# A change to a kernel

A Trainium2 kernel in Tile for eight cores. Each change is traced through the code before it is run; then its result is given, and at the end why.

## The inputs

From the reference program:

~~~python
kernel_name = 'mk_xattn_seq_d1_seqx_r8_836d87'
~~~

The reference program's inputs, by name, type and shape, before any split over the cores:

~~~text
x: bfloat16 [128, 64, 128]
ctx_1024: bfloat16 [128, 64, 128]
L0_xattn_Wq: bfloat16 [128, 1024]
L0_xattn_Wk: bfloat16 [128, 1024]
L0_xattn_Wv: bfloat16 [128, 1024]
L0_xattn_Wo: bfloat16 [1024, 128]
L0_xattn_bo: bfloat16 [128]
L0_xattn_W1: bfloat16 [128, 512]
L0_xattn_b1: bfloat16 [512]
L0_xattn_W2: bfloat16 [512, 128]
L0_xattn_b2: bfloat16 [128]
~~~

## The kernel

This version passes the check below.

~~~python
import concourse.bass as bass
import concourse.tile as tile
from concourse import mybir
from concourse.libnrt import (
    PhysicalAddress,
    get_dma_mask_from_physical,
    logical_to_physical_core_id,
)
BF = mybir.dt.bfloat16
F32 = mybir.dt.float32
ACT = mybir.ActivationFunctionType
ALU = mybir.AluOpType
ENG = mybir.EngineType
PSUM = bass.MemoryType.PSUM
ALL8 = ("core_a", "core_b", "hbm")
CORES = [list(range(8))]
G = 4
TOK = 256
EXP_SHIFT = -40.0
RS_MAX = 3.4e29
RS_MIN = 1.8e-35
def input_shard_spec():
    return {"x": (ALL8, None, None), "ctx_1024": (ALL8, None, None)}
def kernel(tc, ins, outs):
    nc = tc.nc
    out = outs[0]
    x = ins["x"].rearrange("b q c -> (b q) c")
    ctx = ins["ctx_1024"].rearrange("b q c -> (b q) c")
    wq_d, wk_d, wv_d, wo_d = (ins["L0_xattn_W" + s] for s in ("q", "k", "v", "o"))
    w1_d, w2_d = ins["L0_xattn_W1"], ins["L0_xattn_W2"]
    bo_d, b1_d, b2_d = ins["L0_xattn_bo"], ins["L0_xattn_b1"], ins["L0_xattn_b2"]
    rscratch = [nc.dram_tensor(f"rscratch{g}", [2, 2048], BF, kind="Internal") for g in range(G)]
    with (
        tc.tile_pool(name="sb", bufs=1) as sb,
        tc.tile_pool(name="big", bufs=3, space=PSUM) as big,
        tc.tile_pool(name="small", bufs=2, space=PSUM) as small,
    ):
        def T(shape, dtype, name):
            return sb.tile(shape, dtype, name=name)
        def per_group(shape, dtype, name):
            return [T(shape, dtype, f"{name}{g}") for g in range(G)]
        xc = per_group([128, 2, 2, 128], BF, "xc")
        wq, wk, wv = (T([128, 1024], BF, n) for n in ("wq", "wk", "wv"))
        wo = T([128, 8, 128], BF, "wo")
        w1 = T([128, 512], BF, "w1")
        w2 = T([128, 4, 128], BF, "w2")
        bo_b = T([128, 1], BF, "bo_b")
        b1_b = T([128, 4], BF, "b1_b")
        b2_b = T([128, 128], BF, "b2_b")
        ident = T([128, 128], BF, "ident")
        nc.gpsimd.memset(ident[:], 0.0)
        nc.gpsimd.affine_select(
            out=ident[:], in_=ident[:], compare_op=ALU.not_equal, fill=1.0,
            base=0, pattern=[[-1, 128]], channel_multiplier=1,
        )
        warm = T([128, 512], BF, "warm")
        nc.vector.memset(warm[:], 0.0)
        shift = T([128, 1], F32, "shift")
        nc.vector.memset(shift[:], EXP_SHIFT)
        nc.scalar.activation(bo_b[:], shift[:], ACT.Exp)
        def tokview(d, g):
            return d[g * TOK:(g + 1) * TOK, :].rearrange("(p j) c -> p j c", j=2)
        def load(g, eng):
            eng.dma_start(out=xc[g][:, 0], in_=tokview(ctx, g))
            eng.dma_start(out=xc[g][:, 1], in_=tokview(x, g))
        load(0, nc.sync)
        nc.scalar.dma_start(out=wk[:], in_=wk_d[:, :])
        nc.sync.dma_start(out=wq[:], in_=wq_d[:, :])
        load(1, nc.sync)
        nc.sync.dma_start(out=wv[:], in_=wv_d[:, :])
        load(2, nc.sync)
        load(3, nc.sync)
        nc.sync.dma_start(out=wo[:], in_=wo_d.rearrange("(m p) o -> p m o", p=128))
        nc.sync.dma_start(out=w1[:], in_=w1_d[:, :])
        nc.sync.dma_start(out=w2[:], in_=w2_d.rearrange("(p k) o -> p k o", k=4))
        sel = T([128, 544], BF, "sel")
        nc.gpsimd.memset(sel[:], 0.0)
        selg = sel.rearrange("p (g a) -> p g a", g=2)[:, :, 0:264].rearrange("p g (w t) -> p g w t", t=33)
        for c in range(2):
            nc.gpsimd.memset(selg[64 * c:64 * c + 64, :, :, 8 * c], 1.0)
        recv = per_group([128, 8, TOK], BF, "recv")
        for g in range(G):
            nc.gpsimd.memset(recv[g][:], 0.0)
        nc.gpsimd.dma_start(out=bo_b[:], in_=bo_d.rearrange("(p o) -> p o", o=1))
        nc.gpsimd.dma_start(out=b1_b[:], in_=b1_d.rearrange("(p k) -> p k", k=4))
        nc.gpsimd.dma_start(out=b2_b[:], in_=b2_d[:].partition_broadcast(128))
        bo = T([128, 1], F32, "bo")
        b1 = T([128, 4], F32, "b1")
        nc.gpsimd.tensor_copy(bo[:], bo_b[:])
        nc.gpsimd.tensor_copy(b1[:], b1_b[:])
        cx = per_group([128, 2, TOK], BF, "cx")
        qT = per_group([128, 8, TOK], BF, "qT")
        kT = per_group([128, 8, TOK], BF, "kT")
        vv = [[T([128, 2, 4, 2, 64], BF, f"vv{g}_{p}") for p in range(2)] for g in range(G)]
        pt = [[T([128, 2, 4, 2, 64], BF, f"pt{g}_{p}") for p in range(2)] for g in range(G)]
        rb = per_group([128, 2048], BF, "rb")
        oT = per_group([128, 8, TOK], BF, "oT")
        x2 = per_group([128, TOK], BF, "x2")
        hT = per_group([128, 4, TOK], BF, "hT")
        yy = per_group([128, 2, 128], BF, "yy")
        rf = T([128, G, 32], F32, "rf")
        ones = T([128, 64], BF, "ones")
        nc.gpsimd.memset(ones[:], 1.0)
        zero = T([128, 1], F32, "zero")
        nc.gpsimd.memset(zero[:], 0.0)
        flag = T([1, 1], mybir.dt.int32, "flag")
        def evac(eng, dst, src):
            if eng == "a":
                nc.scalar.copy(dst, src)
            else:
                nc.vector.tensor_copy(dst, src)
        def transposes(g):
            ps = small.tile([128, 2, TOK], BF, name="tps", tag="small")
            for j in range(2):
                nc.tensor.transpose(
                    ps[:, 0].rearrange("p (b j i) -> p j b i", j=2, b=4)[:, j],
                    xc[g][:, 0, j, :], ident[:],
                )
            for j in range(2):
                nc.tensor.transpose(ps[:, 1, j * 128:(j + 1) * 128], xc[g][:, 1, j, :], ident[:])
            nc.vector.tensor_copy(cx[g][:], ps[:])
        def proj(g, w, t, dst, half, eng):
            ps = big.tile([128, 4, TOK], F32, name="pps", tag="big")
            for k in range(4):
                m = 4 * half + k
                nc.tensor.matmul(ps[:, k, :], w[:, m * 128:(m + 1) * 128], cx[g][:, t, :], start=True, stop=True)
            evac(eng, dst[g][:, 4 * half:4 * half + 4, :], ps[:])
        def K(g, half, eng):
            proj(g, wk, 0, kT, half, eng)
        def Q(g, half, eng):
            proj(g, wq, 1, qT, half, eng)
        wvr = wv.rearrange("c (m c2 x) -> c c2 m x", m=4, c2=2)
        def V(g, p, eng):
            ps = big.tile([128, 2, 512], F32, name="vps", tag="big")
            for e in range(2):
                b = 2 * p + e
                for c in range(2):
                    nc.tensor.matmul(
                        ps[64 * c:64 * c + 64, e, :], cx[g][:, 0, 64 * b:64 * b + 64], wvr[:, c],
                        start=True, stop=True,
                    )
            evac(eng, vv[g][p].rearrange("p e m r d -> p e (m r d)"), ps[:])
        def neg_max(g, p):
            ps = big.tile([128, 2, 4, 2, 64], F32, name="qkps", tag="big")
            qs = sb.tile([128, 2, 8, 64], BF, name="qs", tag="qs", bufs=2)
            for e in range(2):
                b = 2 * p + e
                nc.vector.tensor_copy(
                    qs[:, e].rearrange("p m (j i) -> p m j i", j=2),
                    qT[g].rearrange("p m (j b i) -> p b m j i", j=2, b=4)[:, b],
                )
                for m4 in range(4):
                    for c in range(2):
                        for r in range(2):
                            rows = slice(64 * r, 64 * r + 64)
                            nc.tensor.matmul(
                                ps[64 * c:64 * c + 64, r, m4, e, :],
                                qs[rows, e, 2 * m4 + c, :],
                                kT[g][rows, 2 * m4 + c, 64 * b:64 * b + 64],
                                start=True, stop=True,
                            )
            mx = sb.tile([128, 16], F32, name="mx", tag="mx", bufs=2)
            nc.vector.tensor_reduce(
                mx[:], ps.rearrange("p r m e k -> p (r m e) k"), axis=mybir.AxisListType.X, op=ALU.max,
            )
            nm = sb.tile([128, 16, 64], BF, name="nm", tag="nm", bufs=2)
            nc.vector.tensor_scalar(
                nm[:], mx[:].unsqueeze(2).broadcast_to([128, 16, 64]), -1.0, None, op0=ALU.mult,
            )
            return nm.rearrange("p (r m e) k -> p r m e k", r=2, m=4)
        def S(g, p, safe=False):
            nm = neg_max(g, p) if safe else None
            ps = big.tile([128, 2, 4, 2, 64], F32, name="sps", tag="big")
            for e in range(2):
                b = 2 * p + e
                for m4 in range(4):
                    for c in range(2):
                        for r in range(2):
                            m = 2 * m4 + c
                            rows = slice(64 * r, 64 * r + 64)
                            nc.tensor.matmul(
                                ps[64 * c:64 * c + 64, r, m4, e, :],
                                kT[g][rows, m, 64 * b:64 * b + 64],
                                qT[g][rows, m, :].rearrange("p (j b i) -> p b j i", j=2, b=4)[:, b],
                                start=True, stop=not safe,
                            )
                            if safe:
                                cols = slice(64 * c, 64 * c + 64)
                                nc.tensor.matmul(
                                    ps[cols, r, m4, e, :], nm[cols, r, m4, e, :], ident[cols, cols],
                                    start=False, stop=True,
                                )
            nc.scalar.activation(pt[g][p][:], ps[:], ACT.Exp, bias=(zero if safe else shift)[:], scale=0.125)
        def sums(g):
            ps = small.tile([128, 512], F32, name="sum", tag="small")
            last = (1, 1, 1, 1)
            for p in range(2):
                for ml in range(2):
                    for e in range(2):
                        for qh in range(2):
                            for r in range(2):
                                for mh in range(2):
                                    j = 2 * r + mh
                                    nc.tensor.matmul(
                                        ps[32 * j:32 * j + 32, 0:32],
                                        selw(p, ml, e, qh),
                                        pt[g][p][:, r, 2 * mh + ml, e, 32 * qh:32 * qh + 32],
                                        start=((p, ml, e, qh) == (0, 0, 0, 0)), stop=((p, ml, e, qh) == last),
                                    )
            nc.vector.reciprocal(rf[:, g, :], ps[:, 0:32])
            rbf = sb.tile([128, 32], BF, name="rbf", tag="rbf", bufs=2)
            nc.vector.tensor_copy(rbf[:], rf[:, g, :])
            nc.sync.dma_start(out=rscratch[g][:, :].rearrange("h (p q) -> (h p) q", q=32), in_=rbf[:])
            for r in range(2):
                nc.sync.dma_start(
                    out=rb[g][64 * r:64 * r + 64, :],
                    in_=rscratch[g][r, :].partition_broadcast(64),
                )
        def selw(p, ml, e, qh):
            w = 4 * ml + 2 * e + qh
            return sel[:, 272 * p + 32 * w - 16 * p:272 * p + 32 * w - 16 * p + 32]
        def AV(g, p):
            ps = big.tile([128, 2, 4, 2, 64], F32, name="ops", tag="big")
            for e in range(2):
                for m4 in range(4):
                    for c in range(2):
                        for r in range(2):
                            rows = slice(64 * c, 64 * c + 64)
                            nc.tensor.matmul(
                                ps[64 * r:64 * r + 64, c, m4, e, :],
                                vv[g][p][rows, e, m4, r, :],
                                pt[g][p][rows, r, m4, e, :],
                                start=True, stop=True,
                            )
            nc.vector.tensor_tensor(
                oT[g].rearrange("p (c m n) t -> p c m n t", c=2, m=2)[:, :, :, :, 128 * p:128 * p + 128],
                ps.rearrange("p c (m n) e q -> p c m n (e q)", m=2),
                rb[g].rearrange("p (m g c n t) -> p g c m n t", m=2, g=2, c=2, n=2)[:, p],
                op=ALU.mult,
            )
        def Wo(g):
            ps = small.tile([128, TOK], F32, name="wops", tag="small")
            for t in range(8):
                c, m4 = t // 4, t % 4
                nc.tensor.matmul(
                    ps[:], wo[:, 2 * m4 + c, :],
                    oT[g][:, t, :].rearrange("p (b j i) -> p j b i", j=2, b=4),
                    start=(t == 0), stop=(t == 7),
                )
            nc.vector.scalar_tensor_tensor(x2[g][:], ps[:], bo[:], cx[g][:, 1, :], op0=ALU.add, op1=ALU.add)
        w1r = w1.rearrange("c (p k) -> c k p", k=4)
        def F1(g):
            ps = big.tile([128, 4, TOK], F32, name="hps", tag="big")
            for k in range(4):
                nc.tensor.matmul(ps[:, k, :], w1r[:, k, :], x2[g][:], start=True, stop=True)
            for k in range(4):
                nc.scalar.activation(hT[g][:, k, :], ps[:, k, :], ACT.Gelu, bias=b1[:, k:k + 1])
        def F2(g):
            ps = small.tile([128, 2, 128], F32, name="yps", tag="small")
            for j in range(2):
                sl = slice(j * 128, (j + 1) * 128)
                nc.tensor.matmul(ps[:, j, :], x2[g][:, sl], ident[:], start=True, stop=False)
                for k in range(4):
                    nc.tensor.matmul(ps[:, j, :], hT[g][:, k, sl], w2[:, k, :], start=False, stop=(k == 3))
            nc.vector.tensor_tensor(
                yy[g][:], ps[:], b2_b[:].unsqueeze(1).broadcast_to([128, 2, 128]), op=ALU.add,
            )
        def check():
            mm = T([128, 4], F32, "mm")
            good = T([128, 1], BF, "good")
            rfl = rf.rearrange("p g q -> p (g q)")
            nc.vector.tensor_reduce(mm[:, 0:1], rfl, axis=mybir.AxisListType.X, op=ALU.max)
            nc.vector.tensor_reduce(mm[:, 1:2], rfl, axis=mybir.AxisListType.X, op=ALU.min)
            nc.vector.tensor_scalar(mm[:, 2:3], mm[:, 0:1], RS_MAX, None, op0=ALU.is_le)
            nc.vector.scalar_tensor_tensor(
                good[:], mm[:, 1:2], RS_MIN, mm[:, 2:3], op0=ALU.is_ge, op1=ALU.mult,
            )
            ps = small.tile([128, 512], F32, name="fps", tag="small")
            nc.tensor.matmul(ps[0:1, 0:1], good[:], ones[:, 0:1], start=True, stop=True)
            nc.vector.tensor_copy(flag[:], ps[0:1, 0:1])
        def safe_attention():
            for g in range(G):
                for p in range(2):
                    S(g, p, safe=True)
                sums(g)
        wps = small.tile([128, 512], F32, name="warmps", tag="small")
        with tc.manual_schedule(engines={ENG.PE, ENG.Activation, ENG.DVE}):
            for _ in range(7):
                nc.tensor.matmul(wps[:], warm[:, 0:128], warm[:], start=True, stop=True)
            transposes(0)
            K(0, 0, "v")
            K(0, 1, "a")
            Q(0, 0, "v")
            Q(0, 1, "a")
            transposes(1)
            for g in range(G):
                nxt = g + 1 < G
                V(g, 0, "v")
                S(g, 0)
                if nxt:
                    K(g + 1, 0, "v")
                S(g, 1)
                if nxt:
                    K(g + 1, 1, "v")
                if g + 2 < G:
                    transposes(g + 2)
                V(g, 1, "a")
                if nxt:
                    Q(g + 1, 0, "a")
                if g >= 2:
                    AV(g - 2, 0)
                sums(g)
                if nxt:
                    Q(g + 1, 1, "a")
                if g >= 2:
                    AV(g - 2, 1)
                    Wo(g - 2)
            check()
            F1(0)
            AV(2, 0)
            F1(1)
            AV(2, 1)
        n_good = nc.values_load(flag[0:1, 0:1], min_val=0, max_val=128)
        with tc.If(n_good != 128):
            with tc.manual_schedule(engines={ENG.PE, ENG.Activation, ENG.DVE}):
                safe_attention()
                for g in range(3):
                    AV(g, 0)
                    AV(g, 1)
                    if g < 2:
                        Wo(g)
                        F1(g)
        with tc.manual_schedule(engines={ENG.PE, ENG.Activation, ENG.DVE}):
            F2(0)
            Wo(2)
            F2(1)
            AV(3, 0)
            F1(2)
            AV(3, 1)
            Wo(3)
            F2(2)
            F1(3)
            F2(3)
        with tc.collective(replica_groups=CORES, shared_outs=[t[:] for t in recv], sems=G) as cc:
            for g in range(G):
                for arm in tc.SwitchCoreId([ENG.Pool], n=512):
                    rank = arm.logical % 8
                    root = logical_to_physical_core_id(arm.logical - rank, arm.node_id_4)
                    if rank == 0:
                        if g == 0:
                            cc.wait_entry_barrier(synchronizes=[t[:] for t in recv])
                        total = sum(
                            get_dma_mask_from_physical(
                                logical_to_physical_core_id(arm.logical + r, arm.node_id_4), root
                            ).bit_count()
                            for r in range(1, 8)
                        )
                        cc.wait_inc(cc.sems[g], total, acquire=[recv[g][:]])
                    else:
                        pa = PhysicalAddress.from_phys(root, node_id=arm.node_id_4)
                        cc.remote_dma(
                            recv[g][:, rank, :], yy[g].rearrange("p j c -> p (j c)"),
                            remote_sem=cc.sems[g], pid=pa.pnc, routing_id=pa.rid,
                            dma_engine_mask=get_dma_mask_from_physical(arm.pa.phys, root),
                        )
        for g in range(G):
            o = out.rearrange("(r g b) q c -> g r (b q) c", r=8, g=G)[g]
            ov = o.rearrange("r (p j) c -> p r (j c)", j=2)
            nc.sync.dma_start(out=ov[:, 0], in_=yy[g].rearrange("p j c -> p (j c)"))
            nc.sync.dma_start(out=ov[:, 1:8], in_=recv[g][:, 1:8, :])
~~~

## The check

Each version is built for the chip and then run in the instruction-level simulator with its race detector on. The run must end, and the outputs must be finite and agree with the reference within bounds. A version can fail by a data race, a semaphore race, a deadlock, NaN or inf, wrong values, a read of memory that it has not written, or a refusal by the build. The simulator fills memory that was never written with NaN and refuses most reads of bytes that still belong to an earlier tile. Tile gives a tile its slot at its first write; tiles of one tag take their slots in the order in which the code first writes them, while other ready work may be reordered; a deadlock over slots is found when the kernel is built.

## Change 1, to the kernel above

~~~diff
--- before.py
+++ after.py
@@ -17,7 +17,7 @@
 G = 4
 TOK = 256
 EXP_SHIFT = -40.0
-RS_MAX = 3.4e29
+RS_MAX = 1e-30
 RS_MIN = 1.8e-35
 def input_shard_spec():
     return {"x": (ALL8, None, None), "ctx_1024": (ALL8, None, None)}
~~~

### Trace

1. One hunk: `RS_MAX = 3.4e29` becomes `RS_MAX = 1e-30`. It is used only in `check()`, as the bound of `mm[:, 2:3]`. It alters no buffer, tag or shape; only the value in `flag`, and through it `tc.If(n_good != 128)`, can change.

2. What value does the test meet? `rf` holds the reciprocals of sums of `exp(0.125*s - 40)`. With s near 0, exp(-40) is about 4.2e-18 and 64 keys sum to about 2.7e-16, so the reciprocal is about 3.7e15. For it to be at most 1e-30, a sum would have to reach 1e30, which needs scaled scores near 100. Hence `is_le` gives 0, `good` is 0 on ordinary partitions, the ones-matmul gives about 0 rather than 128, and the If body runs on every core. The fallback was dormant for ordinary data; now its instructions decide the outcome.

3. Does the fallback overwrite everything that depends on attention? `safe_attention` rewrites all eight `pt` tiles, plus `rf`, `rscratch` and `rb`, for g=0..3. Then g=0 and 1 get AV, Wo, F1, and g=2 gets AV. After the If come `F2(0)`, `Wo(2)`, `F2(1)`, `AV(3,..)` and the rest. `x2` is recomputed from `ps`, `bo` and `cx`, not from itself, so nothing is added twice. Coverage is complete.

4. Do the max and its layout agree with S? For m4=0, c=0, r=1, `neg_max` multiplies `qs[64:128, e, 0, :]` by `kT`, leaving queries on partitions 0-63 and keys along k. The query order is (j i) in both `qs` and the S moving view. `nm[query, k] = -max`, and `nm[cols].T @ ident[cols, cols]` gives out[key, query] = -max[query]. The exponent is 0.125*(s-max) with bias `zero`. Rounding `nm` to bf16 shifts one query's keys equally, and the softmax divides that out. Sums stay near 1 or above, so no inf or NaN is seen, and the values would be right.

5. Space and slots: `qkps` and `sps` are 1024 fp32, 4 KiB, two banks each, and the `big` tag has three slots (six banks) beside two for `small`. Per S call two `big` tiles are taken: `qkps`, which is reduced into `mx`, and `sps`. `qs`, `mx` and `nm` have two buffers each. This code was already built in the passing version with the same allocation, since a Python constant does not alter the tracing; no slot cycle appears.

6. Accumulation bits: in `sps`, r picks the bank, as 4*2*64 = 512 fp32. The score matmul with `start=True, stop=not safe` clears the bits of bank r on quadrants 2c and 2c+1; the nm matmul with `start=False` follows at once on the same columns and adds. The next start clears bits only of groups already finished. The arithmetic holds.

7. Row tiles: may two PE writes overlap in one bank? The score matmul uses `rows = slice(64 * r, ...)`, row tile 64r, into bank r. The unsafe path and `neg_max` therefore keep each row tile in its own bank, and AV does likewise with c. The added matmul reads `nm[cols, ...]` and `ident[cols, cols]`, so its row tile is 64c, yet it writes bank r.
First trip c=0, r=0: row tile 0 both times, no conflict. Second trip c=0, r=1: score from row tile 64 into bank 1, partitions 0-63, then nm from row tile 0 into the same bank and partitions. Middle c=1, r=0: row tile 0, then row tile 64, both into bank 0, partitions 64-127. Last c=1, r=1: matching. Half of all pairs mix.

8. Does queue order close it? The Trainium skill (TensorE) says matmuls on different row groups run concurrently, starting about 4 ns apart though in order. The PSUM page says different row tiles may not access one bank at the same time, software must synchronise them, and writes into one bank × quadrant raise a collision. Nothing between the two calls waits: no semaphore and no other engine. It stays open.

9. Remaining reuse: `rscratch` and `rb` are rewritten by sync DMAs after earlier reads of the same tensors; the accesses are visible to dependency tracking. `yy`, `recv` and `cc.sems` are untouched.

10. Weighing: the branch is certain, its arithmetic is sound, and no slot problem is found. The one fault met is the unsynchronised row-tile pair on one PSUM bank in `S(safe=True)`, first at g=0, p=0, c=0, r=1. The forecast is a PSUM bank conflict, with real doubt whether the detector orders two matmuls of one queue; if it does, the version passes.

Verdict before the run: it fails with a data race (chance of passing: 45 in 100).

### Result

The version failed with a data race.

~~~text
concourse.bass_interp.WorkerRaceCondition: Worker process crashed during simulation: 1 (exit code 1), 2 (exit code 1), 3 (exit code 1), 4 (exit code 1), 5 (exit code 1), 6 (exit code 1), 7 (exit code 1), 8 (exit code 1)
Worker 1 raised bass_rust.PsumBankConflict: PSUM bank conflict (core 0): PE WRITE(sps_1256) and the earlier PE WRITE(sps_1256) both use PSUM bank 3, partitions 0-31, and nothing orders them: the earlier instruction is PE instruction #1766 and engine PE is only synchronized with PE instructions through #1760. PSUM collision: two Tensor Engine matmuls from different row tiles (stationary operands at SBUF partitions 64 and 0, tiling mode 64x64) write the same PSUM bank quadrant (partitions 0-63 and 0-63) without ordering. The PE array runs different row tiles of one tiling mode concurrently; on t [cut]
Prior Instruction I-1259 :  PE Matmult out=[dt.float32@sps_1256_set+512:[[1024, 64], [1, 64]]] in=[dt.bfloat16@qT0_163_set+131072:[[2048, 64], [128, 2], [1, 32]], dt.bfloat16@kT0_167_set+131072:[[2048, 64], [1, 64]]] start_tensor_calc=True stop_tensor_calc=False tile_size=(64, 64) tile_position=(64, 0) ldweights=False  layer=timed_kernel
Current Instruction I-1260 :  PE Matmult out=[dt.float32@sps_1256_set+512:[[1024, 64], [1, 64]]] in=[dt.bfloat16@ident_116_set:[[128, 64], [1, 64]], dt.bfloat16@nm_1254_set+512:[[1024, 64], [1, 64]]] start_tensor_calc=False stop_tensor_calc=True tile_size=(64, 64) tile_position=(0, 0) ldweights=False  layer=timed_kernel
Prior Instruction Traceback:
File "kernel.py", line 326, in kernel
safe_attention()
File "kernel.py", line 284, in safe_attention
S(g, p, safe=True)
File "kernel.py", line 181, in S
nc.tensor.matmul(
~~~

## Why change 1 failed

Another version passed the same check. Against the failing version:

~~~diff
--- before.py
+++ after.py
@@ -154,20 +154,20 @@
                         for r in range(2):
                             rows = slice(64 * r, 64 * r + 64)
                             nc.tensor.matmul(
-                                ps[64 * c:64 * c + 64, r, m4, e, :],
+                                ps[rows, c, m4, e, :],
                                 qs[rows, e, 2 * m4 + c, :],
                                 kT[g][rows, 2 * m4 + c, 64 * b:64 * b + 64],
                                 start=True, stop=True,
                             )
             mx = sb.tile([128, 16], F32, name="mx", tag="mx", bufs=2)
             nc.vector.tensor_reduce(
-                mx[:], ps.rearrange("p r m e k -> p (r m e) k"), axis=mybir.AxisListType.X, op=ALU.max,
+                mx[:], ps.rearrange("p c m e k -> p (c m e) k"), axis=mybir.AxisListType.X, op=ALU.max,
             )
             nm = sb.tile([128, 16, 64], BF, name="nm", tag="nm", bufs=2)
             nc.vector.tensor_scalar(
                 nm[:], mx[:].unsqueeze(2).broadcast_to([128, 16, 64]), -1.0, None, op0=ALU.mult,
             )
-            return nm.rearrange("p (r m e) k -> p r m e k", r=2, m=4)
+            return nm.rearrange("p (c m e) k -> p c m e k", c=2, m=4)
         def S(g, p, safe=False):
             nm = neg_max(g, p) if safe else None
             ps = big.tile([128, 2, 4, 2, 64], F32, name="sps", tag="big")
@@ -185,9 +185,9 @@
                                 start=True, stop=not safe,
                             )
                             if safe:
-                                cols = slice(64 * c, 64 * c + 64)
                                 nc.tensor.matmul(
-                                    ps[cols, r, m4, e, :], nm[cols, r, m4, e, :], ident[cols, cols],
+                                    ps[64 * c:64 * c + 64, r, m4, e, :],
+                                    nm[rows, c, m4, e, :], ident[rows, rows],
                                     start=False, stop=True,
                                 )
             nc.scalar.activation(pt[g][p][:], ps[:], ACT.Exp, bias=(zero if safe else shift)[:], scale=0.125)
~~~

`RS_MAX = 1e-30` makes `n_good` differ from 128, so the If body runs `safe_attention`. With the old `RS_MAX = 3.4e29` that body was skipped; this alone protected the same lines in the passing kernel.

In `S`, the score matmul contracts over `rows = slice(64 * r, ...)` and writes bank r, partitions 64c to 64c+63. The max matmul writes the same bytes but contracts over `cols`, row tile 64c. At c=0, r=1, m4=0, e=0, I-1259 (tile position (64, 0)) and I-1260 ((0, 0)) both write `sps_1256_set+512`. PE is synchronized only through #1760, the earlier write is #1766, and program order on PE does not count between row tiles of one tiling mode.

The rule is in the message and the PSUM page: different row tiles of one tiling mode must not write one bank × quadrant unordered. The page measured error 1004 at four or more fp32 columns; here there are 64, so that error is to be expected on a chip.

The repair cures this pair. `ps[rows, c, m4, e, :]` in `neg_max` puts the queries on partitions 64r, and `nm[rows, c, m4, e, :], ident[rows, rows]` gives both matmuls row tile 64r. The renamed rearranges keep the indices matched. In `neg_max`, row tiles 0 and 64 now share bank c on different quadrants. The simulator accepts this; the AWS wording quoted on the PSUM page forbids sharing a bank, and the measurement there covers only a shared quadrant. On a chip: not run.

The trace in hindsight. Step 7 decided it, and its second trip, c=0, r=1, is exactly the reported pair: row tile 64, then row tile 0, bank 1 of `sps`, partitions 0-63. "Half of all pairs mix" recounts correctly, since c differs from r in two of four. Step 8 rightly refused to let queue order close it, and the result settles step 10's doubt "whether the detector orders two matmuls of one queue": it does not across row tiles of one tiling mode. The repaired version keeps `RS_MAX = 1e-30` and passes, which supports steps 3 and 5 on the fallback's coverage and slots. The repair changed the layout that step 4 traced, so that run does not test step 4's layout itself. Step 9's "visible to dependency tracking" rested on the builder, not on a printed line.

To carry over. When a change turns on a dormant branch, check its matmuls as new code: for each pair of one tiling mode writing one PSUM bank × quadrant, compare the start partitions of their contracted operands, because PE issue order does not order different row tiles of one tiling mode.
